# A change to a kernel

A Trainium2 kernel in raw Bass. Each change is traced through the code before it is run; then its result is given, and at the end why.

## The inputs

From the reference program:

~~~python
kernel_name = 'mk_sandwich_d1_jaxref_r8_6a6fe5'
~~~

The reference program's inputs, by name, type and shape:

~~~text
L0_attn_x: float32 [4, 512, 128]
L0_attn_w_qkv: float32 [384, 128]
L0_attn_w_out: float32 [128, 128]
L0_ffn_router_w: float32 [128, 8]
L0_ffn_w1: float32 [8, 128, 128]
L0_ffn_w2: float32 [8, 128, 128]
L0_ffn_shared_gate_up: float32 [128, 256]
L0_ffn_shared_down: float32 [128, 128]
L0_ffn_shared_gate_w: float32 [128, 1]
~~~

## The kernel

This version passes the check below. Parts that the changes do not touch are left out, as marked.

~~~python
import math
from contextlib import ExitStack
import concourse.bass as bass
from concourse import mybir
F32 = mybir.dt.float32
F32R = mybir.dt.float32r
U32 = mybir.dt.uint32
ACT = mybir.ActivationFunctionType
ALU = mybir.AluOpType
AX = mybir.AxisListType
P = 128
B, T, D = 4, 512, 128
NT = T // P
HT = NT // 2
H, HD = 16, 8
G = 4
HG = H // G
KEYS = 64
KB = NT * KEYS
SNAKE = 23
E = 8
RC = E + 2
VW = 32
QSCALE = float(HD) ** -0.5
EPS = 1e-5
ADDED = 4
TANH = 4
MROW = 96
C_ID, C_SEL = 0, P
C_HM = C_SEL + G * 8 * 32
C_ONE = C_HM + HG
C_VM = C_ONE + G * HG
C_VB = C_VM + 2
C_IO = C_VB + VW
C_END = C_IO + E
def snake_parts():
    rows = T // SNAKE
    return rows - rows % 2, rows * SNAKE
def hidden_bank(n):
    if n == E + 4:
        return 1
    return 4 + n % 2 if n < E + 2 else (2, 4, 3)[(n - E - 2) % 3]
def output_bank(m, tile=0):
    if m == (E + 1) * B - 1 and tile >= HT:
        return 0
    return (3, 0)[m % 2] if m < E + 1 else 5 + (m - E - 1) % 3
def scalar_k(b, k):
    return k in ((-1, 1, 3) if b == B - 1 else (-1, 1, 3, 5))
def weighted(m, tiles=NT):
    b, k = m // (E + 1), m % (E + 1) - 1
    mine = [(c, j) for c in range(B) for j in range(-1, E) if scalar_k(c, j) == scalar_k(b, k)]
    return "yb" if scalar_k(b, k) else "ya", NT * mine.index((b, k)) + tiles
def made(b, k):
    if b == 0:
        return ("sh0", k + 2) if k < TANH else ("sh", k - TANH + 1)
    return "sh", E - TANH + (E + 1) * (b - 1) + k + 2
def program(nc, x, w_qkv, w_out, router_w, w1, w2, gate_up, down, gate_w, consts, out):
    rows, tail = snake_parts()
    with ExitStack() as ctx:
        def sb(name, shape, dt=F32):
            return ctx.enter_context(nc.sbuf_tensor(name, shape, dt))
        def sem(name):
            return ctx.enter_context(nc.semaphore(name))
        cst = sb("cst", [P, C_END])
        sel = sb("sel", [P, G, 8, 32], F32R)
        X = sb("X", [P, B, NT, D])
        XN = sb("XN", [P, 2, NT, D])
        xTh = sb("xTh", [P, T], F32R)
        xTl = sb("xTl", [P, T], F32R)
        wqkv_n = sb("wqkv_n", [P, 3, D])
        wqkvh = sb("wqkvh", [P, 3, D], F32R)
        wqkvl = sb("wqkvl", [P, 3, D], F32R)
        wout_n = sb("wout_n", [P, D])
        woT = sb("woT", [P, D])
        qch = sb("qch", [P, T], F32R)
        qcl = sb("qcl", [P, T], F32R)
        kch = sb("kch", [P, KB], F32R)
        kcl = sb("kcl", [P, KB], F32R)
        xkh = sb("xkh", [P, NT, P], F32R)
        xkl = sb("xkl", [P, NT, P], F32R)
        Qs = sb("Qs", [P, 2, G, T], F32R)
        Ks = sb("Ks", [P, G, KB], F32R)
        Kb = sb("Kb", [P, 2, G, NT, HG, KEYS], F32R)
        Vb = sb("Vb", [P, 2, NT, H // 2, VW])
        AVs = sb("AVs", [P, 2, 2 * P])
        kone = sb("kone", [P, G, HG, KEYS], F32R)
        negm = sb("negm", [P, 2, NT, H])
        Mq = sb("Mq", [P, 2, NT, P], F32R)
        Pr = sb("Pr", [P, 4, 4, P])
        rden = sb("rden", [P, 2, 2, H, 2])
        Y = sb("Y", [P, NT, D])
        O = sb("O", [P, 2, NT, D])
        oT = sb("oT", [P, T])
        TR = sb("TR", [P, B, NT, D])
        X3 = sb("X3", [P, NT, D])
        XH = sb("XH", [P, B, T], F32R)
        XL = sb("XL", [P, B, T], F32R)
# ... lines 98 to 100 left out
        w2n = sb("w2n", [P, E, D])
        gun = sb("gun", [P, 2, D])
        guh = sb("guh", [P, 2, D], F32R)
        gul = sb("gul", [P, 2, D], F32R)
        dwn = sb("dwn", [P, D])
        rwn = sb("rwn", [P, RC])
        rwh = sb("rwh", [P, RC], F32R)
        rwl = sb("rwl", [P, RC], F32R)
        hs0 = sb("hs0", [P, 4, T])
        th = XN[:].rearrange("p n t d -> p n (t d)")
        hs = Pr[:].rearrange("p n j q -> p n (j q)")
        acc = X
        Tm = sb("Tm", [P, 3, NT, D])
        FO = XN
        LG = sb("LG", [P, B, NT, RC])
        DL = sb("DL", [P, B, NT, E + 1])
        EX = sb("EX", [P, B, NT, E + 1])
        EZ = sb("EZ", [P, B, NT])
        PB = sb("PB", [P, B, NT, E])
        M8 = sb("M8", [P, B, NT, 8])
        I8 = sb("I8", [P, B, NT, 8], U32)
        EQ = sb("EQ", [P, B, 2, NT, E])
        CW = sb("CW", [P, B, NT, E])
        nmx = sb("nmx", [P, B, 3, NT])
        SG = sb("SG", [P, B, NT])
        mh = sb("mh", [P, B, NT])
        ST = sb("ST", [P, 4, B, NT, 6])
        MV = sb("MV", [P, 4, B, NT, 2])
        VE = sb("VE", [P, 4, B, NT])
        RS = sb("RS", [P, 4, B, NT])
        NM = sb("NM", [P, 4, B, NT])
# ... lines 132 to 134 left out
        ps = [ctx.enter_context(nc.psum_tensor(f"bank{i}", [P, 512], F32)) for i in range(8)]
        S1, S2 = ps[0:2], ps[2:4]
        PA, PBk = ps[4], ps[5]
        PC, PD = ps[6], ps[7]
        names = ("yz ld_cst ld_wqkv ld_wout ld_w1 ld_w2 ld_gu ld_dwn ld_rw "
                 "selr kones vones mzero nhalf_set base_set wT woT_ps wTh wTl woTr "
                 "w1hs w1ls guhs guls rwhs rwls rwz "
                 "xn xT_ps xh xl qc xk qh ql kc kh kl v_ps vb qs_ps qs_a qs_d ks_ps ks kb_d "
                 "s1 mx mq mT_ps mev_a mev_d s2 ex pv avc at rd on oT_ps oTs y tr x3n x3T_ps x3h x3l rt lg "
                 "nx dl ez sm pb m8 i8 eq cw sg "
                 "yc h th_s sh0 sh hp ys ya yb pa fa f1 f2 mh_s step").split()
        S = {n: sem(n) for n in names}
        ld_x = [sem(f"ld_x{b}") for b in range(B)]
        st, ag, ve, pw, nm = ([sem(f"{n}{k}") for k in range(4)] for n in ("st", "ag", "ve", "pw", "nm"))
        stored = [sem(f"stored{b}") for b in range(B)]
        ld_id, kdma = sem("ld_id"), sem("kdma")
        ident = cst[:, C_ID:C_ID + P]
        x_v = x.rearrange("b (t p) d -> b p t d", p=P)
        out_v = out.rearrange("b (t p) d -> b p t d", p=P)
        def bank(t, n, w=P):
            return t[:, 0:n * w].rearrange("p (n w) -> p n w", n=n)
        def y_bank(b):
            return PA if b + 1 < B - 1 else S1[0]
        def x3_bank(b):
            return PA if b + 2 < B - 1 else S1[1]
        def s2_bank(n):
            return n % 2 if n < 8 * (B - 1) else 0
        def snake(src, dst):
            s = src[:, 0:rows * SNAKE].rearrange("p (r two c) -> p r two c", two=2, c=SNAKE)
            d = dst[:, 0:rows * SNAKE].rearrange("p (r two c) -> p r two c", two=2, c=SNAKE)
            return [(s[:, :, 0], d[:, :, 0]), (s[:, :, 1, ::-1], d[:, :, 1]), (src[:, tail:T], dst[:, tail:T])]
        def wait_made(engine, b, k):
            name, value = made(b, k)
            engine.wait_ge(S[name], value)
        def wait_weighted(engine, m):
            name, value = weighted(m)
            engine.wait_ge(S[name], value)
        block = ctx.enter_context(nc.Block())
        @block.sync
        def _(sp):
# ... lines 175 to 178 left out
            for b in range(2, B):
                sp.dma_start(X[:, b], x_v[b]).then_inc(ld_x[b], 16)
            sp.dma_start(rwn[:, 0:E], router_w).then_inc(S["ld_rw"], 16)
            sp.dma_start(rwn[:, E:E + 1], gate_w).then_inc(S["ld_rw"], 16)
            sp.dma_start(gun[:], gate_up.rearrange("d (c f) -> d c f", c=2)).then_inc(S["ld_gu"], 16)
            sp.dma_start(w1n[:], w1.rearrange("e d f -> d e f")).then_inc(S["ld_w1"], 16)
# ... lines 185 to 187 left out
            for u in range(2):
                for s in range(NT):
                    sp.dma_start(Kb[MROW:P, u, :, s].bitcast(F32), kone[MROW:P].bitcast(F32)).then_inc(kdma, 16)
            for b in range(B - 1):
                sp.wait_ge(S["f2"], NT * (b + 1))
# ... lines 193 to 200 left out
        def _(pool):
            nc.gpsimd.memset(nhalf[:], -0.5).then_inc(S["nhalf_set"], 1)
            nc.gpsimd.memset(base[:, :, 0:E], math.e).then_inc(S["base_set"], 1)
            nc.gpsimd.memset(base[:, :, E:E + 1], 1 / math.e).then_inc(S["base_set"], 1)
            nc.gpsimd.memset(rwn[:, E + 1:RC], 0.0).then_inc(S["rwz"], 1)
            nc.gpsimd.memset(Mq[:].bitcast(F32), 0.0).then_inc(S["mzero"], 1)
            def w_low(lo, full, hi, hs_, n, signal):
                pool.wait_ge(hs_, n)
                nc.gpsimd.tensor_tensor(lo, full, hi.bitcast(F32), ALU.subtract).then_inc(signal, 1)
            def key_columns(b):
                if b >= 1:
                    pool.wait_ge(S["v_ps"], b)
                for to, src, done in ((xkh, xTh, "xh"), (xkl, xTl, "xl")):
                    pool.wait_ge(S[done], 3 * (b + 1))
                    nc.gpsimd.tensor_copy(
                        to[:].rearrange("p s (two k) -> p s two k", two=2),
                        src[:, 0:T:2].rearrange("p (s k) -> p s k", s=NT).unsqueeze(2)
                        .to_broadcast([P, NT, 2, KEYS])).then_inc(S["xk"], 1)
            def router_exp(b):
                pool.wait_ge(S["base_set"], 2)
                pool.wait_ge(S["dl"], 2 * (b + 1))
                nc.gpsimd.tensor_tensor(EX[:, b], base[:], DL[:, b], ALU.pow).then_inc(S["ez"], 2)
            def powers(k, b):
                pool.wait_ge(ve[k], b + 1)
                if k == 0 and b == 0:
                    pool.wait_ge(S["nhalf_set"], 1)
                nc.gpsimd.tensor_tensor(RS[:, k, b], VE[:, k, b], nhalf[:], ALU.pow).then_inc(pw[k], 1)
            powers(0, 0)
            powers(0, 1)
            key_columns(0)
            powers(0, 2)
            key_columns(1)
            powers(0, 3)
            w_low(rwl[:], rwn[:], rwh[:], S["rwhs"], 1, S["rwls"])
            w_low(gul[:], gun[:], guh[:], S["guhs"], 1, S["guls"])
            def add_weighted(b):
                for j in (1, 2) if b < B - 1 else (1,):
                    pool.wait_ge(S["yb"], weighted((E + 1) * b + 2 * j + 2)[1])
                    if j == 2:
                        pool.wait_ge(S["pa"], 2 * b + 1)
                    nc.gpsimd.tensor_tensor(Tm[:, 0], Tm[:, 0], Tm[:, j], ALU.add).then_inc(S["pa"], 1)
            for i in range(B):
                if i >= 1:
                    powers(1, i - 1)
                if i + 2 < B:
                    key_columns(i + 2)
                if i >= 1:
                    powers(2, i - 1)
                if i == B - 1:
                    add_weighted(0)
                if i == 0:
                    w_low(w1l[:], w1n[:], w1h[:], S["w1hs"], 1, S["w1ls"])
            router_exp(B - 2)
            for b in range(B - 1):
# ... lines 255 to 261 left out
            for h in range(2):
                pool.wait_ge(ve[3], B + h)
                nc.gpsimd.tensor_tensor(RS[:, 3, B - 1, HT * h:HT * (h + 1)], VE[:, 3, B - 1, HT * h:HT * (h + 1)],
                                        nhalf[:, 0:HT], ALU.pow).then_inc(pw[3], 1)
        @block.tensor
        def _(pe):
            mm, tp = nc.tensor.matmul, nc.tensor.transpose
            def weights_T():
                pe.wait_ge(ld_id, 16)
                pe.wait_ge(S["ld_wqkv"], 16)
                for c in range(3):
                    i = tp(PC[:, c * P:(c + 1) * P], wqkv_n[:, c], ident)
                i.then_inc(S["wT"], 1)
                pe.wait_ge(S["ld_wout"], 16)
                tp(PD[:, 0:P], wout_n[:], ident).then_inc(S["woT_ps"], 1)
            def warm_up(n, width=T):
                for _ in range(n):
                    mm(S1[0][:, 0:width], Y[:, 0], Y[:].rearrange("p t d -> p (t d)")[:, 0:width], start=True, stop=True)
            def x_T(b):
                if b >= 1:
                    pe.wait_ge(S["qs_a"], 3 * b)
                if b >= 3:
                    pe.wait_ge(S["yc"], b - 2)
                for t in range(NT):
                    pe.wait_ge(S["xn"], NT * b + t + 1)
                    i = tp(PA[:, t * P:(t + 1) * P], XN[:, b % 2, t], ident)
                i.then_inc(S["xT_ps"], 1)
            def split3(out_, wh, wl, vh, vl):
                mm(out_, wh, vh, start=True, stop=False)
                mm(out_, wl, vh, start=False, stop=False)
                return mm(out_, wh, vl, start=False, stop=True)
            def qkv(b):
                pe.wait_ge(S["xh"], 3 * (b + 1))
                pe.wait_ge(S["xl"], 3 * (b + 1))
                if b == 0:
                    pe.wait_ge(S["wTh"], 1)
                    pe.wait_ge(S["wTl"], 1)
                else:
                    pe.wait_ge(S["vb"], 2 * b)
                split3(PBk[:], wqkvh[:, 0], wqkvl[:, 0], xTh[:], xTl[:]).then_inc(S["qc"], 1)
                split3(PA[:, 0:KB], wqkvh[:, 1], wqkvl[:, 1], xTh[:, 0:T:2], xTl[:, 0:T:2]).then_inc(S["kc"], 1)
            def select_k(b):
                if b == 0:
                    pe.wait_ge(S["selr"], 1)
                pe.wait_ge(S["kh"], b + 1)
                pe.wait_ge(S["kl"], b + 1)
                for half in range(2):
                    if half == 1:
                        pe.wait_ge(S["qh"], b + 1)
                        pe.wait_ge(S["ql"], b + 1)
                    for g in (0, 1):
                        o = (PA, PBk)[half][0:MROW, g * KB:(g + 1) * KB]
                        mm(o, sel[:, 2 * half + g, 4:7], kch[:], start=True, stop=False)
                        i = mm(o, sel[:, 2 * half + g, 5:8], kcl[:], start=False, stop=True)
                    i.then_inc(S["ks_ps"], 1)
            def select_q(b, g):
                if g < 2:
                    pe.wait_ge(S["ks"], 2 * b + g + 1)
                else:
                    pe.wait_ge(S["qs_a"], 3 * b + g - 1)
                o = (PA, PBk)[g % 2][0:MROW, :]
                mm(o, sel[:, g, 0:3], qch[:], start=True, stop=False)
                mm(o, sel[:, g, 2:5], qcl[:], start=False, stop=True).then_inc(S["qs_ps"], 1)
            def values(b):
                pe.wait_ge(S["qs_d"], b + 1)
                pe.wait_ge(S["xk"], 2 * b + 2)
                for s in range(NT):
                    o = PBk[:, s * P:(s + 1) * P]
                    mm(o, xkh[:, s], wqkvh[:, 2], start=True, stop=False)
                    mm(o, xkh[:, s], wqkvl[:, 2], start=False, stop=False)
                    i = mm(o, xkl[:, s], wqkvh[:, 2], start=False, stop=True)
                i.then_inc(S["v_ps"], 1)
            def scores_q(b, s, halves=(0, 1)):
                for half in halves:
                    n = (b * NT + s) * 2 + half
                    if half == 0:
                        pe.wait_ge(S["qs_a"], 3 * b + 2)
                        pe.wait_ge(S["kb_d"], HG * (b + 1))
                    else:
                        pe.wait_ge(S["qs_a"], 3 * b + 3)
                        pe.wait_ge(S["qs_d"], b + 1)
                    if n >= 2:
                        pe.wait_ge(S["mx"], n - 1)
                    for j in range(2):
                        g = 2 * half + j
                        i = mm(S1[n % 2][:, j * 256:(j + 1) * 256], Qs[0:MROW, b % 2, g, s * P:(s + 1) * P],
                               Kb[0:MROW, b % 2, g, s], start=True, stop=True)
                    i.then_inc(S["s1"], 1)
            def max_T(b):
                pe.wait_ge(S["mq"], 2 * (b + 1))
                if b >= 1:
                    pe.wait_ge(S["avc"], NT * b)
                for s in range(NT):
                    i = tp(PC[:, s * P:(s + 1) * P], Mq[:, b % 2, s].bitcast(F32), ident)
                i.then_inc(S["mT_ps"], 1)
# ... lines 357 to 370 left out
            def attend(b, s):
                if s == 0:
                    pe.wait_ge(S["mev_a"], 2 * b + 2)
                if NT * b + s >= 1:
                    pe.wait_ge(S["avc"], NT * b + s)
                pe.wait_ge(S["vb"], 2 * (b + 1))
                pe.wait_ge(S["vones"], 2)
                for half in range(2):
# ... lines 379 to 384 left out
            def attend_T(b, s):
                pe.wait_ge(S["avc"], NT * b + s + 1)
                if s == 0 and b >= 1:
                    pe.wait_ge(S["oTs"], b)
                if s == 2:
                    pe.wait_ge(S["on"], 2 * b + 1)
                for half in range(2):
                    c = (s % 2) * 2 * P + half * P
                    i = tp(PD[:, c:c + P], AVs[:, s % 2, half * P:(half + 1) * P], ident)
                i.then_inc(S["at"], 1)
            def output_T(b):
                pe.wait_ge(S["on"], 2 * (b + 1))
                for s in range(NT):
                    i = tp(PD[:, s * P:(s + 1) * P], O[:, b % 2, s], ident)
                i.then_inc(S["oT_ps"], 1)
            def project(b):
                pe.wait_ge(S["oTs"], b + 1)
                if b == 0:
                    pe.wait_ge(S["woTr"], 1)
                if b < B - 2:
                    pe.wait_ge(S["qs_a"], 3 * (b + 3))
                elif b < B - 1:
                    pe.wait_ge(S["mx"], 8 * B)
                else:
                    wait_weighted(pe, E - 1)
                for s in range(NT):
                    i = mm(y_bank(b)[:, s * P:(s + 1) * P], oT[:, s * P:(s + 1) * P], woT[:], start=True, stop=True)
                i.then_inc(S["y"], 1)
            def moe_in(b):
                pe.wait_ge(S["x3n"], NT * (b + 1))
                if b < B - 3:
                    pe.wait_ge(S["yc"], b + 2)
                else:
                    pe.wait_ge(S["mx"], 8 * B)
                if b == B - 1:
                    wait_made(pe, 1, 0)
                for s in range(NT):
                    i = tp(x3_bank(b)[:, s * P:(s + 1) * P], X3[:, s], ident)
                i.then_inc(S["x3T_ps"], 1)
            def router(b):
                pe.wait_ge(S["x3h"], b + 1)
                pe.wait_ge(S["x3l"], b + 1)
                pe.wait_ge(S["rwhs"], 1)
                pe.wait_ge(S["rwls"], 1)
                for s in range(NT):
                    xh, xl = XH[:, b, s * P:(s + 1) * P], XL[:, b, s * P:(s + 1) * P]
                    o = x3_bank(b)[:, s * RC:(s + 1) * RC]
                    mm(o, xh, rwh[:], start=True, stop=False)
                    mm(o, xh, rwl[:], start=False, stop=False)
                    i = mm(o, xl, rwh[:], start=False, stop=True)
                i.then_inc(S["rt"], 1)
            pe.wait_ge(S["yz"], 1)
            warm_up(2)
            weights_T()
            warm_up(1, 256)
            x_T(0)
# ... lines 441 to 490 left out
                attend(i, 3)
                attend_T(i, 3)
            def hidden(n, wh, wl, b):
                if b == 0:
                    if n == 0:
                        pe.wait_ge(S["vb"], 2 * B)
                        pe.wait_ge(S["qs_a"], 3 * B)
                        pe.wait_ge(S["yc"], B - 2)
                        pe.wait_ge(S["lg"], B - 3)
                    elif n == 3:
                        pe.wait_ge(S["hp"], 1)
                    elif n >= 2:
                        wait_made(pe, 0, max(n - 4, -1))
                elif n < E + 5:
# ... lines 505 to 508 left out
                    else:
                        pe.wait_ge(S["lg"], B - 1)
                elif n == E + 7:
                    wait_weighted(pe, E)
                else:
# ... lines 514 to 516 left out
                    else:
                        wait_made(pe, c, max(m - 2, -1))
                split3(ps[hidden_bank(n)][:], wh, wl, XH[:, b], XL[:, b]).then_inc(S["h"], 1)
            def outputs(n, lhs, w):
                if n < E + 1:
# ... lines 522 to 539 left out
            def gate(b):
                hidden((E + 2) * b, guh[:, 0], gul[:, 0], b)
            def up(b):
                hidden((E + 2) * b + 1, guh[:, 1], gul[:, 1], b)
            def expert_h(b, e):
                hidden((E + 2) * b + 2 + e, w1h[:, e], w1l[:, e], b)
            def shared_o(b):
                pe.wait_ge(S["hp"], b + 1)
                outputs((E + 1) * b, (hs0 if b == 0 else hs)[:, 3], dwn[:])
            def expert_o(b, e):
                wait_made(pe, b, e)
                outputs((E + 1) * b + 1 + e, (hs0 if b == 0 else hs)[:, e % 3], w2n[:, e])
# ... lines 552 to 618 left out
        def _(act):
            A = nc.scalar.activation
            act.dma_start(X[:, 0], x_v[0]).then_inc(ld_x[0], 16)
            act.dma_start(cst[:, 0:P], consts[:, 0:P]).then_inc(ld_id, 16)
            def normalise_x(b):
                act.wait_ge(nm[0], b + 1)
                act.wait_ge(ld_x[b], 16)
                if b >= 2:
                    act.wait_ge(S["xT_ps"], b - 1)
                for t in range(NT):
                    A(XN[:, b % 2, t], X[:, b, t], ACT.Identity, scale=RS[:, 0, b, t:t + 1],
                      bias=NM[:, 0, b, t:t + 1]).then_inc(S["xn"], 1)
            def x_high(b):
                act.wait_ge(S["xT_ps"], b + 1)
                if b >= 1:
                    act.wait_ge(S["kc"], b)
                    act.wait_ge(S["xk"], 2 * b)
                for s_, d_ in snake(PA, xTh):
                    A(d_, s_, ACT.Copy).then_inc(S["xh"], 1)
            def max_rows(b):
                act.wait_ge(S["mT_ps"], b + 1)
                if b >= 2:
                    act.wait_ge(S["s2"], 8 * (b - 1))
                for g in range(2):
                    A(Qs[MROW:P, b % 2, g], PC[MROW:P, 0:T], ACT.Copy).then_inc(S["mev_a"], 1)
            def qk_high(b):
                act.wait_ge(S["qc"], b + 1)
                if b >= 1:
                    act.wait_ge(S["qs_ps"], G * b)
                A(qch[:], PBk[:], ACT.Copy, scale=QSCALE).then_inc(S["qh"], 1)
                act.wait_ge(S["kc"], b + 1)
                if b >= 1:
                    act.wait_ge(S["ks_ps"], 2 * b)
                A(kch[:], PA[:, 0:KB], ACT.Copy).then_inc(S["kh"], 1)
            def o_copy(b):
                act.wait_ge(S["oT_ps"], b + 1)
                if b >= 1:
                    act.wait_ge(S["y"], b)
                A(oT[:], PD[:], ACT.Copy).then_inc(S["oTs"], 1)
            def y_copy(b):
                act.wait_ge(S["y"], b + 1)
                if b >= 1:
                    act.wait_ge(S["tr"], NT * b)
                A(Y[:], bank(y_bank(b), NT), ACT.Copy).then_inc(S["yc"], 1)
            def q_rows(b, g):
                if b >= 2:
                    act.wait_ge(S["s2"], 8 * (b - 1))
                act.wait_ge(S["qs_ps"], G * b + g + 1)
                A(Qs[0:MROW, b % 2, g], (PA, PBk)[g % 2][0:MROW, :], ACT.Copy).then_inc(S["qs_a"], 1)
            def k_rows(b, half):
                act.wait_ge(S["ks_ps"], 2 * b + half + 1)
                if b >= 1:
                    act.wait_ge(S["kb_d"], HG * b)
                A(Ks[0:MROW, 2 * half:2 * half + 2], (PA, PBk)[half][0:MROW, :].rearrange(
                    "p (g n) -> p g n", g=2), ACT.Copy).then_inc(S["ks"], 1)
            def v_blocks(b):
                act.wait_ge(S["v_ps"], b + 1)
                if b == 0:
                    act.wait_ge(S["vones"], 2)
                if b >= 2:
                    act.wait_ge(S["pv"], NT * (b - 1))
                v = PBk[:].rearrange("p (j two c) -> p j two c", two=2, c=HD)
                o = Vb[:, b % 2].rearrange("p s j c -> p (s j) c")
                for j in range(2):
                    A(o[:, :, j * HD:(j + 1) * HD], v[:, :, j], ACT.Copy,
                      scale=cst[:, C_VM + j:C_VM + j + 1]).then_inc(S["vb"], 1)
            def attended(b, s):
                n = NT * b + s
                act.wait_ge(S["pv"], n + 1)
                if n >= 2:
                    act.wait_ge(S["at"], n - 1)
                A(AVs[:, s % 2], PC[:, (s % 2) * 2 * P:(s % 2 + 1) * 2 * P], ACT.Copy).then_inc(S["avc"], 1)
            def exps(b, s, halves=(0, 1)):
                for half in halves:
                    n = (b * NT + s) * 2 + half
                    act.wait_ge(S["s2"], n + 1)
                    if n >= 4:
                        act.wait_ge(S["pv"], (n - 4) // 2 + 1)
                    A(Pr[:, n % 4], bank(S2[s2_bank(n)], 4), ACT.Exp).then_inc(S["ex"], 1)
            def normalise_3(b, tiles=range(NT)):
                act.wait_ge(nm[2], b + 1)
                if b >= 1:
                    act.wait_ge(S["x3T_ps"], b)
                for t in tiles:
                    A(X3[:, t], TR[:, b, t], ACT.Identity, scale=RS[:, 2, b, t:t + 1],
                      bias=NM[:, 2, b, t:t + 1]).then_inc(S["x3n"], 1)
            def x3_high(b):
                act.wait_ge(S["x3T_ps"], b + 1)
                A(XH[:, b], x3_bank(b)[:], ACT.Copy).then_inc(S["x3h"], 1)
            def router_exp(b):
                act.wait_ge(S["dl"], 2 * (b + 1))
                A(EX[:, b, :, 0:E], DL[:, b, :, 0:E], ACT.Exp).then_inc(S["ez"], 1)
                A(EX[:, b, :, E:E + 1], DL[:, b, :, E:E + 1], ACT.Exp, scale=-1.0).then_inc(S["ez"], 1)
# ... lines 712 to 714 left out
            act.wait_ge(S["wT"], 1)
            A(wqkvh[:], bank(PC, 3), ACT.Copy).then_inc(S["wTh"], 1)
            x_high(0)
            act.wait_ge(S["woT_ps"], 1)
            A(woT[:], PD[:, 0:P], ACT.Copy).then_inc(S["woTr"], 1)
            act.wait_ge(S["ld_cst"], 16)
            A(kone[MROW:P], cst[MROW:P, C_ONE:C_ONE + G * HG].rearrange("p (g h) -> p g h", g=G).unsqueeze(3)
              .to_broadcast([P - MROW, G, HG, KEYS]), ACT.Copy).then_inc(S["kones"], 1)
            qk_high(0)
            k_rows(0, 0)
            k_rows(0, 1)
            for g in range(G - 1):
                q_rows(0, g)
            normalise_x(1)
            v_blocks(0)
            x_high(1)
            act.wait_ge(S["ld_rw"], 32)
            act.wait_ge(S["rwz"], 1)
            A(rwh[:], rwn[:], ACT.Copy).then_inc(S["rwhs"], 1)
            act.wait_ge(S["ld_gu"], 16)
            A(guh[:], gun[:], ACT.Copy).then_inc(S["guhs"], 1)
            qk_high(1)
            k_rows(1, 0)
            k_rows(1, 1)
            act.wait_ge(S["ld_w1"], 16)
            A(w1h[:], w1n[:], ACT.Copy).then_inc(S["w1hs"], 1)
            normalise_x(2)
            for i in range(B - 1):
# ... lines 743 to 775 left out
            def tanh(k):
                n, m = (0, 0) if k < 0 else (k + 2, k + 1)
                act.wait_ge(S["h"], n + 1)
                if m == 0:
                    act.wait_ge(S["s2"], 8 * (B - 1))
                if m >= 2:
                    act.wait_ge(S["sh0"], m - 1)
                A(th[:, m % 2], ps[hidden_bank(n)][:], ACT.Tanh, scale=0.5).then_inc(S["th_s"], 1)
# ... lines 784 to 812 left out
            def finish_out(b, t0=0, t1=NT):
                act.wait_ge(S["mh_s"], 2 * (b + 1) + (2 if t0 else 0))
                if b >= 2:
                    act.wait_ge(stored[b - 2], 16)
                for t in range(t0, t1):
                    act.wait_ge(S["f1"], NT * b + t + 1)
                    A(FO[:, b % 2, t], acc[:, b, t], ACT.Identity, bias=mh[:, b, t:t + 1]).then_inc(S["f2"], 1)
# ... lines 820 to 872 left out
        def _(dve):
            V = nc.vector
            steps = [0]
            def link(ins):
                steps[0] += 1
                ins.then_inc(S["step"], 1)
                dve.wait_ge(S["step"], steps[0])
            def stats(k, b, tiles, t0=0, t1=NT):
                for t in range(t0, t1):
                    V.bn_stats(ST[:, k, b, t], tiles[t]).then_inc(st[k], 1)
                for t in range(t0, t1):
                    dve.wait_ge(st[k], NT * b + t + 1)
                    V.bn_aggr(MV[:, k, b, t], ST[:, k, b, t]).then_inc(ag[k], 1)
                dve.wait_ge(ag[k], NT * b + t1)
                V.tensor_scalar(VE[:, k, b, t0:t1], MV[:, k, b, t0:t1, 1], EPS, None, ALU.add).then_inc(ve[k], 1)
            def neg_mean(k, b):
                dve.wait_ge(pw[k], b + 1)
                V.scalar_tensor_tensor(out=NM[:, k, b], in0=MV[:, k, b, :, 0], scalar=-1.0, in1=RS[:, k, b],
                                       op0=ALU.mult, op1=ALU.mult).then_inc(nm[k], 1)
            def stats_x(b):
                dve.wait_ge(ld_x[b], 16)
                stats(0, b, [X[:, b, t] for t in range(NT)])
            def x_low(b):
                dve.wait_ge(S["xh"], 3 * (b + 1))
                if b >= 1:
                    dve.wait_ge(S["kc"], b)
                    dve.wait_ge(S["xk"], 2 * b)
                for (s_, d_), (_, h_) in zip(snake(PA, xTl), snake(PA, xTh)):
                    V.tensor_tensor(d_, s_, h_.bitcast(F32), ALU.subtract).then_inc(S["xl"], 1)
            def qk_low(b):
                dve.wait_ge(S["qh"], b + 1)
                V.scalar_tensor_tensor(out=qcl[:], in0=PBk[:], scalar=QSCALE, in1=qch[:].bitcast(F32),
                                       op0=ALU.mult, op1=ALU.subtract).then_inc(S["ql"], 1)
                dve.wait_ge(S["kh"], b + 1)
                V.tensor_tensor(kcl[:], PA[:, 0:KB], kch[:].bitcast(F32), ALU.subtract).then_inc(S["kl"], 1)
            def k_blocks(b):
                dve.wait_ge(S["ks"], 2 * b + 2)
                if b >= 2:
                    dve.wait_ge(S["s2"], 8 * (b - 1))
                for h in range(HG):
                    V.tensor_scalar(Kb[0:MROW, b % 2, :, :, h].rearrange("p g s k -> p (g s) k"),
                                    Ks[0:MROW].bitcast(F32).rearrange("p g (s k) -> p (g s) k", k=KEYS),
                                    cst[0:MROW, C_HM + h:C_HM + h + 1], None, ALU.mult).then_inc(S["kb_d"], 1)
            def max_rows(b):
                dve.wait_ge(S["mev_a"], 2 * b + 1)
                if b >= 2:
                    dve.wait_ge(S["s2"], 8 * (b - 1))
                V.tensor_copy(Qs[MROW:P, b % 2, 2:4], Qs[MROW:P, b % 2, 0:1].bitcast(F32)
                              .to_broadcast([P - MROW, 2, T])).then_inc(S["mev_d"], 1)
            def q_rows(b):
                if b >= 2:
                    dve.wait_ge(S["s2"], 8 * (b - 1))
                dve.wait_ge(S["qs_ps"], G * b + G)
                V.tensor_copy(Qs[0:MROW, b % 2, G - 1], PBk[0:MROW, :]).then_inc(S["qs_d"], 1)
            def maxima(b, s):
                for half in range(2):
                    n = (b * NT + s) * 2 + half
                    dve.wait_ge(S["s1"], n + 1)
                    V.tensor_reduce(negm[:, b % 2, s, 8 * half:8 * half + 8], bank(S1[n % 2], 8, KEYS), AX.X,
                                    ALU.max, negate=True).then_inc(S["mx"], 1)
            def max_split(b):
                dve.wait_ge(S["mx"], 8 * (b + 1))
                if b == 0:
                    dve.wait_ge(S["mzero"], 1)
                V.tensor_copy(Mq[:, b % 2, :, MROW:MROW + H], negm[:, b % 2]).then_inc(S["mq"], 1)
                dve.wait_ge(S["mq"], 2 * b + 1)
                V.tensor_tensor(Mq[:, b % 2, :, MROW + H:P], negm[:, b % 2],
                                Mq[:, b % 2, :, MROW:MROW + H].bitcast(F32), ALU.subtract).then_inc(S["mq"], 1)
            def divide(b, c):
                dve.wait_ge(S["at"], NT * b + 2 * c + 2)
                o = PD[:].rearrange("p (j w) -> p j w", w=VW)
                V.reciprocal(rden[:, b % 2, c], o[:, :, 2 * HD:2 * HD + 2]).then_inc(S["rd"], 1)
                dve.wait_ge(S["rd"], 2 * b + c + 1)
                V.tensor_tensor(O[:, b % 2, 2 * c:2 * c + 2].rearrange("p s (j two d) -> p (s j) two d", two=2, d=HD),
                                o[:, :, 0:2 * HD].rearrange("p j (two d) -> p j two d", two=2),
                                rden[:, b % 2, c].unsqueeze(3).to_broadcast([P, H, 2, HD]),
                                ALU.mult).then_inc(S["on"], 1)
            def residual(b):
                dve.wait_ge(S["yc"], b + 1)
                stats(1, b, [Y[:, t] for t in range(NT)])
            def residual2(b):
                neg_mean(1, b)
                for t in range(NT):
                    V.scalar_tensor_tensor(out=TR[:, b, t], in0=Y[:, t], scalar=RS[:, 1, b, t:t + 1],
                                           in1=X[:, b, t], op0=ALU.mult, op1=ALU.add).then_inc(S["tr"], 1)
                dve.wait_ge(S["tr"], NT * (b + 1))
                stats(2, b, [TR[:, b, t] for t in range(NT)])
            def x3_low(b):
                dve.wait_ge(S["x3h"], b + 1)
                V.tensor_tensor(XL[:, b], x3_bank(b)[:], XH[:, b].bitcast(F32), ALU.subtract).then_inc(S["x3l"], 1)
            def route(b):
                dve.wait_ge(S["rt"], b + 1)
                V.tensor_copy(LG[:, b], bank(x3_bank(b), NT, RC)).then_inc(S["lg"], 1)
                dve.wait_ge(S["lg"], b + 1)
                V.tensor_reduce(nmx[:, b, 0], LG[:, b, :, 0:E], AX.X, ALU.max, negate=True).then_inc(S["nx"], 1)
                dve.wait_ge(S["nx"], b + 1)
                V.tensor_tensor(DL[:, b, :, 0:E], LG[:, b, :, 0:E], nmx[:, b, 0].unsqueeze(2).to_broadcast([P, NT, E]),
                                ALU.add).then_inc(S["dl"], 1)
                V.tensor_copy(DL[:, b, :, E:E + 1], LG[:, b, :, E:E + 1]).then_inc(S["dl"], 1)
            def route2(b):
                def wide(a):
                    return a.unsqueeze(2).to_broadcast([P, NT, E])
                dve.wait_ge(S["ez"], 2 * (b + 1))
                V.tensor_scalar(EZ[:, b], EX[:, b, :, E], 1.0, None, ALU.add).then_inc(S["sm"], 1)
                link(V.tensor_reduce(nmx[:, b, 1], EX[:, b, :, 0:E], AX.X, ALU.add))
                dve.wait_ge(S["sm"], b + 1)
# ... lines 979 to 1002 left out
            dve.wait_ge(S["wTh"], 1)
            V.tensor_tensor(wqkvl[:], bank(PC, 3), wqkvh[:].bitcast(F32), ALU.subtract).then_inc(S["wTl"], 1)
            x_low(0)
            neg_mean(0, 1)
# ... lines 1007 to 1009 left out
            for u in range(2):
                V.tensor_copy(Vb[:, u].rearrange("p s j c -> p (s j) c"), cst[:, C_VB:C_VB + VW].unsqueeze(1)
                              .to_broadcast([P, NT * H // 2, VW])).then_inc(S["vones"], 1)
            k_blocks(0)
            stats_x(2)
# ... lines 1015 to 1053 left out
            def accumulate(b, k):
# ... lines 1055 to 1061 left out
                for t in range(NT):
                    name, value = weighted(n - k + before, t + 1)
                    dve.wait_ge(S[name], value)
                    V.scalar_tensor_tensor(out=acc[:, b, t], in0=ps[output_bank(n)][:, t * P:(t + 1) * P],
                                           scalar=CW[:, b, t, k:k + 1], in1=acc[:, b, t],
                                           op0=ALU.mult, op1=ALU.add).then_inc(S["ya"], 1)
            def add_other(b):
                dve.wait_ge(S["pa"], 2 * (b + 1) - (b == B - 1))
                dve.wait_ge(S["ya"], weighted((E + 1) * b + (ADDED if b == B - 1 else E - 1) + 1)[1])
                V.tensor_tensor(acc[:, b], acc[:, b], Tm[:, 0], ALU.add).then_inc(S["fa"], 1)
            def norm_out(b):
                dve.wait_ge(S["ya"], weighted((E + 1) * b + E)[1])
                dve.wait_ge(S["fa"], b + 1)
                stats(3, b, [acc[:, b, t] for t in range(NT)])
            def last_expert():
                b, k, n = B - 1, E - 1, (E + 1) * B - 1
                dve.wait_ge(S["ya"], weighted(n - 1)[1])
                for h in range(2):
                    dve.wait_ge(S["ys"], n + 1 + h)
                    for t in range(HT * h, HT * (h + 1)):
                        V.scalar_tensor_tensor(out=acc[:, b, t], in0=ps[output_bank(n, t)][:, t * P:(t + 1) * P],
                                               scalar=CW[:, b, t, k:k + 1], in1=acc[:, b, t],
                                               op0=ALU.mult, op1=ALU.add).then_inc(S["ya"], 1)
                    dve.wait_ge(S["ya"], weighted(n, HT * (h + 1))[1])
                    stats(3, b, [acc[:, b, t] for t in range(NT)], HT * h, HT * (h + 1))
            def finish(b, t0=0, t1=NT):
                done = 2 * b + (2 if t0 else 0)
                dve.wait_ge(pw[3], b + (2 if t0 else 1))
                V.tensor_tensor(mh[:, b, t0:t1], MV[:, 3, b, t0:t1, 0], RS[:, 3, b, t0:t1],
                                ALU.mult).then_inc(S["mh_s"], 1)
                for t in range(t0, t1):
                    V.scalar_tensor_tensor(out=acc[:, b, t], in0=acc[:, b, t], scalar=RS[:, 3, b, t:t + 1],
                                           in1=TR[:, b, t], op0=ALU.mult, op1=ALU.add).then_inc(S["f1"], 1)
                    if t == t0:
                        dve.wait_ge(S["mh_s"], done + 1)
                        V.tensor_tensor(mh[:, b, t0:t1], NM[:, 1, b, t0:t1], mh[:, b, t0:t1],
                                        ALU.subtract).then_inc(S["mh_s"], 1)
            def silu_0(k):
                n, m = (0, 0) if k < 0 else (k + 2, k + 1)
                dve.wait_ge(S["th_s"], m + 1)
                if k >= 3:
                    dve.wait_ge(S["ys"], k - 1)
                V.scalar_tensor_tensor(out=hs0[:, k % 3 if k >= 0 else 3], in0=th[:, m % 2], scalar=1.0,
                                       in1=ps[hidden_bank(n)][:], op0=ALU.add, op1=ALU.mult).then_inc(S["sh0"], 1)
            def gated(b):
                n = (E + 2) * b + 1
                dve.wait_ge(S["h"], n + 1)
                wait_made(dve, b, -1)
                h_ = (hs0 if b == 0 else hs)[:, 3]
                V.scalar_tensor_tensor(out=h_, in0=h_, scalar=0.5 if b == 0 else 1.0, in1=ps[hidden_bank(n)][:],
                                       op0=ALU.mult, op1=ALU.mult).then_inc(S["hp"], 1)
# ... lines 1113 to 1188 left out
        half = (p // KEYS == j).astype(np.float32)
# ... lines 1190 to 1193 left out
_INS = ["L0_attn_x", "L0_attn_w_qkv", "L0_attn_w_out", "L0_ffn_router_w", "L0_ffn_w1", "L0_ffn_w2",
        "L0_ffn_shared_gate_up", "L0_ffn_shared_down", "L0_ffn_shared_gate_w"]
def kernel(**inputs):
# ... lines 1197 to 1202 left out
    for n, a in named:
        arrays[f"in_{n}"] = a
        args.append(nc.dram_tensor(f"in_{n}", a.shape, mybir.dt.from_np(a.dtype), kind="ExternalInput").ap())
    out = nc.dram_tensor("out", (B, T, D), F32, kind="ExternalOutput").ap()
# ... lines 1207 to 1210 left out
~~~

## The check

Each version is built for the chip and then run in the instruction-level simulator with its race detector on. The run must end, and the outputs must be finite and agree with the reference within bounds. A version can fail by a data race, a semaphore race, a deadlock, NaN or inf, wrong values, a read of memory that it has not written, or a refusal by the build. The simulator fills memory that was never written with NaN and refuses most reads of bytes that still belong to an earlier tile.

## Change 1, to the kernel above

~~~diff
--- before.py
+++ after.py
@@ -76,8 +76,7 @@
         qcl = sb("qcl", [P, T], F32R)
         kch = sb("kch", [P, KB], F32R)
         kcl = sb("kcl", [P, KB], F32R)
-        xkh = sb("xkh", [P, NT, P], F32R)
-        xkl = sb("xkl", [P, NT, P], F32R)
+        vT = sb("vT", [P, NT, 2, KEYS])
         Qs = sb("Qs", [P, 2, G, T], F32R)
         Ks = sb("Ks", [P, G, KB], F32R)
         Kb = sb("Kb", [P, 2, G, NT, HG, KEYS], F32R)
@@ -104,8 +103,7 @@
         gul = sb("gul", [P, 2, D], F32R)
         dwn = sb("dwn", [P, D])
         rwn = sb("rwn", [P, RC])
-        rwh = sb("rwh", [P, RC], F32R)
-        rwl = sb("rwl", [P, RC], F32R)
+        rws = sb("rws", [P, 2, RC], F32R)
         hs0 = sb("hs0", [P, 4, T])
         th = XN[:].rearrange("p n t d -> p n (t d)")
         hs = Pr[:].rearrange("p n j q -> p n (j q)")
@@ -139,7 +137,7 @@
         names = ("yz ld_cst ld_wqkv ld_wout ld_w1 ld_w2 ld_gu ld_dwn ld_rw "
                  "selr kones vones mzero nhalf_set base_set wT woT_ps wTh wTl woTr "
                  "w1hs w1ls guhs guls rwhs rwls rwz "
-                 "xn xT_ps xh xl qc xk qh ql kc kh kl v_ps vb qs_ps qs_a qs_d ks_ps ks kb_d "
+                 "xn xT_ps xh xl qc vt vtd qh ql kc kh kl v_ps vb qs_ps qs_a qs_d ks_ps ks kb_d "
                  "s1 mx mq mT_ps mev_a mev_d s2 ex pv avc at rd on oT_ps oTs y tr x3n x3T_ps x3h x3l rt lg "
                  "nx dl ez sm pb m8 i8 eq cw sg "
                  "yc h th_s sh0 sh hp ys ya yb pa fa f1 f2 mh_s step").split()
@@ -207,15 +205,6 @@
             def w_low(lo, full, hi, hs_, n, signal):
                 pool.wait_ge(hs_, n)
                 nc.gpsimd.tensor_tensor(lo, full, hi.bitcast(F32), ALU.subtract).then_inc(signal, 1)
-            def key_columns(b):
-                if b >= 1:
-                    pool.wait_ge(S["v_ps"], b)
-                for to, src, done in ((xkh, xTh, "xh"), (xkl, xTl, "xl")):
-                    pool.wait_ge(S[done], 3 * (b + 1))
-                    nc.gpsimd.tensor_copy(
-                        to[:].rearrange("p s (two k) -> p s two k", two=2),
-                        src[:, 0:T:2].rearrange("p (s k) -> p s k", s=NT).unsqueeze(2)
-                        .to_broadcast([P, NT, 2, KEYS])).then_inc(S["xk"], 1)
             def router_exp(b):
                 pool.wait_ge(S["base_set"], 2)
                 pool.wait_ge(S["dl"], 2 * (b + 1))
@@ -227,11 +216,9 @@
                 nc.gpsimd.tensor_tensor(RS[:, k, b], VE[:, k, b], nhalf[:], ALU.pow).then_inc(pw[k], 1)
             powers(0, 0)
             powers(0, 1)
-            key_columns(0)
             powers(0, 2)
-            key_columns(1)
             powers(0, 3)
-            w_low(rwl[:], rwn[:], rwh[:], S["rwhs"], 1, S["rwls"])
+            w_low(rws[:, 1], rwn[:], rws[:, 0], S["rwhs"], 1, S["rwls"])
             w_low(gul[:], gun[:], guh[:], S["guhs"], 1, S["guls"])
             def add_weighted(b):
                 for j in (1, 2) if b < B - 1 else (1,):
@@ -242,8 +229,6 @@
             for i in range(B):
                 if i >= 1:
                     powers(1, i - 1)
-                if i + 2 < B:
-                    key_columns(i + 2)
                 if i >= 1:
                     powers(2, i - 1)
                 if i == B - 1:
@@ -296,15 +281,17 @@
                 if b == 0:
                     pe.wait_ge(S["wTh"], 1)
                     pe.wait_ge(S["wTl"], 1)
-                else:
+                split3(PA[:, 0:KB], wqkvh[:, 1], wqkvl[:, 1], xTh[:, 0:T:2], xTl[:, 0:T:2]).then_inc(S["kc"], 1)
+                split3(PA[:, KB:2 * KB], wqkvh[:, 2], wqkvl[:, 2], xTh[:, 0:T:2], xTl[:, 0:T:2]).then_inc(S["vt"], 1)
+                if b >= 1:
                     pe.wait_ge(S["vb"], 2 * b)
                 split3(PBk[:], wqkvh[:, 0], wqkvl[:, 0], xTh[:], xTl[:]).then_inc(S["qc"], 1)
-                split3(PA[:, 0:KB], wqkvh[:, 1], wqkvl[:, 1], xTh[:, 0:T:2], xTl[:, 0:T:2]).then_inc(S["kc"], 1)
             def select_k(b):
                 if b == 0:
                     pe.wait_ge(S["selr"], 1)
                 pe.wait_ge(S["kh"], b + 1)
                 pe.wait_ge(S["kl"], b + 1)
+                pe.wait_ge(S["vtd"], b + 1)
                 for half in range(2):
                     if half == 1:
                         pe.wait_ge(S["qh"], b + 1)
@@ -324,12 +311,8 @@
                 mm(o, sel[:, g, 2:5], qcl[:], start=False, stop=True).then_inc(S["qs_ps"], 1)
             def values(b):
                 pe.wait_ge(S["qs_d"], b + 1)
-                pe.wait_ge(S["xk"], 2 * b + 2)
                 for s in range(NT):
-                    o = PBk[:, s * P:(s + 1) * P]
-                    mm(o, xkh[:, s], wqkvh[:, 2], start=True, stop=False)
-                    mm(o, xkh[:, s], wqkvl[:, 2], start=False, stop=False)
-                    i = mm(o, xkl[:, s], wqkvh[:, 2], start=False, stop=True)
+                    i = tp(PBk[:, s * P:(s + 1) * P], vT[:, s].rearrange("p two k -> p (two k)"), ident)
                 i.then_inc(S["v_ps"], 1)
             def scores_q(b, s, halves=(0, 1)):
                 for half in halves:
@@ -428,10 +411,9 @@
                 pe.wait_ge(S["rwls"], 1)
                 for s in range(NT):
                     xh, xl = XH[:, b, s * P:(s + 1) * P], XL[:, b, s * P:(s + 1) * P]
-                    o = x3_bank(b)[:, s * RC:(s + 1) * RC]
-                    mm(o, xh, rwh[:], start=True, stop=False)
-                    mm(o, xh, rwl[:], start=False, stop=False)
-                    i = mm(o, xl, rwh[:], start=False, stop=True)
+                    o = x3_bank(b)[:, 2 * s * RC:2 * (s + 1) * RC]
+                    mm(o, xh, rws[:].rearrange("p two c -> p (two c)"), start=True, stop=False)
+                    i = mm(o[:, 0:RC], xl, rws[:, 0], start=False, stop=True)
                 i.then_inc(S["rt"], 1)
             pe.wait_ge(S["yz"], 1)
             warm_up(2)
@@ -631,8 +613,7 @@
             def x_high(b):
                 act.wait_ge(S["xT_ps"], b + 1)
                 if b >= 1:
-                    act.wait_ge(S["kc"], b)
-                    act.wait_ge(S["xk"], 2 * b)
+                    act.wait_ge(S["qc"], b)
                 for s_, d_ in snake(PA, xTh):
                     A(d_, s_, ACT.Copy).then_inc(S["xh"], 1)
             def max_rows(b):
@@ -642,14 +623,19 @@
                 for g in range(2):
                     A(Qs[MROW:P, b % 2, g], PC[MROW:P, 0:T], ACT.Copy).then_inc(S["mev_a"], 1)
             def qk_high(b):
+                act.wait_ge(S["kc"], b + 1)
+                if b >= 1:
+                    act.wait_ge(S["ks_ps"], 2 * b)
+                A(kch[:], PA[:, 0:KB], ACT.Copy).then_inc(S["kh"], 1)
+                act.wait_ge(S["vt"], b + 1)
+                if b >= 1:
+                    act.wait_ge(S["v_ps"], b)
+                A(vT[:], PA[:, KB:2 * KB].rearrange("p (s k) -> p s k", s=NT).unsqueeze(2)
+                  .to_broadcast([P, NT, 2, KEYS]), ACT.Copy).then_inc(S["vtd"], 1)
                 act.wait_ge(S["qc"], b + 1)
                 if b >= 1:
                     act.wait_ge(S["qs_ps"], G * b)
                 A(qch[:], PBk[:], ACT.Copy, scale=QSCALE).then_inc(S["qh"], 1)
-                act.wait_ge(S["kc"], b + 1)
-                if b >= 1:
-                    act.wait_ge(S["ks_ps"], 2 * b)
-                A(kch[:], PA[:, 0:KB], ACT.Copy).then_inc(S["kh"], 1)
             def o_copy(b):
                 act.wait_ge(S["oT_ps"], b + 1)
                 if b >= 1:
@@ -730,7 +716,7 @@
             x_high(1)
             act.wait_ge(S["ld_rw"], 32)
             act.wait_ge(S["rwz"], 1)
-            A(rwh[:], rwn[:], ACT.Copy).then_inc(S["rwhs"], 1)
+            A(rws[:, 0], rwn[:], ACT.Copy).then_inc(S["rwhs"], 1)
             act.wait_ge(S["ld_gu"], 16)
             A(guh[:], gun[:], ACT.Copy).then_inc(S["guhs"], 1)
             qk_high(1)
@@ -895,16 +881,15 @@
             def x_low(b):
                 dve.wait_ge(S["xh"], 3 * (b + 1))
                 if b >= 1:
-                    dve.wait_ge(S["kc"], b)
-                    dve.wait_ge(S["xk"], 2 * b)
+                    dve.wait_ge(S["qc"], b)
                 for (s_, d_), (_, h_) in zip(snake(PA, xTl), snake(PA, xTh)):
                     V.tensor_tensor(d_, s_, h_.bitcast(F32), ALU.subtract).then_inc(S["xl"], 1)
             def qk_low(b):
+                dve.wait_ge(S["kh"], b + 1)
+                V.tensor_tensor(kcl[:], PA[:, 0:KB], kch[:].bitcast(F32), ALU.subtract).then_inc(S["kl"], 1)
                 dve.wait_ge(S["qh"], b + 1)
                 V.scalar_tensor_tensor(out=qcl[:], in0=PBk[:], scalar=QSCALE, in1=qch[:].bitcast(F32),
                                        op0=ALU.mult, op1=ALU.subtract).then_inc(S["ql"], 1)
-                dve.wait_ge(S["kh"], b + 1)
-                V.tensor_tensor(kcl[:], PA[:, 0:KB], kch[:].bitcast(F32), ALU.subtract).then_inc(S["kl"], 1)
             def k_blocks(b):
                 dve.wait_ge(S["ks"], 2 * b + 2)
                 if b >= 2:
@@ -962,7 +947,8 @@
                 V.tensor_tensor(XL[:, b], x3_bank(b)[:], XH[:, b].bitcast(F32), ALU.subtract).then_inc(S["x3l"], 1)
             def route(b):
                 dve.wait_ge(S["rt"], b + 1)
-                V.tensor_copy(LG[:, b], bank(x3_bank(b), NT, RC)).then_inc(S["lg"], 1)
+                V.tensor_reduce(LG[:, b], x3_bank(b)[:, 0:2 * NT * RC].rearrange("p (s two c) -> p s c two", s=NT, two=2),
+                                AX.X, ALU.add).then_inc(S["lg"], 1)
                 dve.wait_ge(S["lg"], b + 1)
                 V.tensor_reduce(nmx[:, b, 0], LG[:, b, :, 0:E], AX.X, ALU.max, negate=True).then_inc(S["nx"], 1)
                 dve.wait_ge(S["nx"], b + 1)
~~~

### Trace

1. The diff, hunk by hunk.
- Buffers: `xkh`, `xkl` go and `vT` [P, 4, 2, 64] F32 comes. `rwh`, `rwl` become `rws` [P, 2, 10].
- Semaphores: `xk` is replaced by `vt` and `vtd`.
- Pool: `key_columns` and its calls go. `w_low` now targets `rws[:, 1]`.
- PE `qkv`: K goes to PA[0:256], then V transposed to PA[256:512], then Q to PBk. The `vb` wait moves before Q.
- PE `select_k`: gains a `vtd` wait. `values` becomes four transposes of `vT`.
- PE `router`: one 20-column matmul plus one 10-column matmul per tile.
- ACT: `x_high` waits on `qc`. `qk_high` does K, then the `vT` copy, then Q. The write of `rws[:, 0]` is renamed.
- DVE: `x_low` waits on `qc`. `qk_low` does K, then Q. `route` reduces pairs.

2. Does the new V have the right values? `split3(PA[:, KB:2 * KB], wqkvh[:, 2], wqkvl[:, 2], xTh[:, 0:T:2], ...)` gives features on partitions and 256 key columns. The ACT copy repeats each 64-key block, so `vT[:, s]` is 128 columns. The transpose gives [repeated keys, features], the same shape and order as the old `xkh[:, s]` product. Input and `ident` are F32 and the PSUM output is F32. The operands are legal and the values agree.

3. Who writes `vT` before it is read? `values(b)` waits only for `qs_d` >= b+1. That needs `qs_ps` 4b+4, so it comes after `select_k(b)`, which waits for `vtd` >= b+1. For b=0 that is `vtd` 1. The overwrite at b=1 waits for `v_ps` >= 1 and at b=3 for `v_ps` >= 3. Reads and overwrites of `vT` are ordered.

4. Is xTh or xTl overwritten while in use? `x_high(1)` waits for `qc` >= 1. Q is now last in `qkv(0)`, and the Trainium skill's TensorE page has matmuls complete in program order. K and V reads are therefore finished. The Pool reads of xTh are gone, so dropping `xk` loses nothing. At b=3, `qc` >= 3 does the same job.

5. Are K and V in PA safe against the x transpose? `qkv(b)` waits for `xh` and `xl` >= 3(b+1), which are the last ACT and DVE readers of PA. PBk is guarded by `vb` >= 2b before Q. `select_k` overwrites all of PA[0:512] in half 0, after `kh`, `kl` and `vtd`. The byte overlaps are covered.

6. Do the reorderings deadlock? On trip 0, PE issues K, V, Q without needing ACT in between. ACT takes `kc`, `vt`, `qc` in that order, and DVE takes `kh`, `qh`. At b=1, PE waits for `vb` >= 2 before Q. ACT runs `v_blocks(0)` before `x_high(1)` and `qk_high(1)`, so `v_ps` >= 1 is met too. Later trips stand in left-out loops, but each new wait is on a value that the same b's flow already needs. No cycle shows.

7. Router: per tile, `o` is 20 columns, tile 3 ending at column 80. The first matmul starts the group and sets bits on all 20. The second adds `xl*rwh` to the first 10. The next tile's start clears the bank's bits but not its data, and the earlier tile is already complete. No `stop=True` matmul writes columns 10 to 19, but `last_mm` has no effect on the chip. `route` adds the two halves over the innermost `two` and writes [P, 4, 10]. `rws[:, 1]` and `rws[:, 0]` are written before `rwls` and `rwhs`, which `router` awaits. The sum is the same three products.

8. Does any engine now touch bank PA while PE writes it? PE issues:
`split3(PA[:, 0:KB], ...).then_inc(S["kc"], 1)`
`split3(PA[:, KB:2 * KB], ...).then_inc(S["vt"], 1)`
with no wait between. ACT does `act.wait_ge(S["kc"], b + 1)` and then `A(kch[:], PA[:, 0:KB], ...)`. At b=0 the ACT read needs only `kc` = 1, reached when the third K matmul ends. Three more 256-column matmuls to the same bank follow directly. The columns differ (bytes 0-1023 against 1024-2047), but PA is one 2 KiB bank and both use all 128 partitions. The Trainium skill's PSUM page says a TensorE write and a ScalarE read in one bank and quadrant at once collide even at disjoint columns, and that guarding must be by bank.

9. Could an earlier wait hold ACT until `vt`? For b=0 ACT does the weight copies, `x_high(0)`, the `woT` and `kone` copies, then `qk_high(0)`. Those might delay ACT in time, but none is tied to `vt`. For b=1, `ks_ps` >= 2 and `rwhs`/`guhs` work precede it, and again nothing names `vt`. In the printed lines no order shows on any trip b=0..3.

10. A second pair: `kh` releases DVE's `V.tensor_tensor(kcl[:], PA[:, 0:KB], ...)`. ACT meanwhile runs `A(vT[:], PA[:, KB:2 * KB]...)` once `vt` arrives. Neither waits for the other. The PSUM page counts ScalarE read against VectorE read on one bank as a collision. Before the change, the next ACT read of PA, `k_rows`, waited for `ks_ps`, and so for `kl`. That protection does not cover the new ACT read.

11. Is this a habit of the remaining code? Printed neighbours separate by bank: `select_k` puts its halves in PA and PBk, `attend` waits for `avc` before reusing PC, `attend_T` waits for `on` at s=2, and `output_bank` sends the last expert's later tiles to bank 0. The new K/V sharing stands apart from them.

12. Space: `vT` is 2048 bytes per partition against 4096 removed, and `rws` equals the old pair. No growth.

13. Weighing: values, lifetimes and progress hold up. The unordered PE write against ACT read of bank PA comes first, in the first `qkv`, with the ACT/DVE read pair right behind it. The bytes are disjoint, so a checker that looked at bytes only would let it through. The check counts PSUM bank conflicts, so the forecast is a data race on PA.

Verdict before the run: it fails with a data race (chance of passing: 27 in 100).

### Result

The version failed with a data race.

~~~text
PsumBankConflict: PSUM bank conflict (core 0): Activation READ(bank4) and the earlier PE WRITE(bank4) both use PSUM bank 4, partitions 0-31, and nothing orders them: the earlier instruction is PE instruction #18 and engine Activation is only synchronized with PE instructions through #15.
Prior Instruction I-189 :  PE Matmult out=[dt.float32@bank4_set+256:[[512, 128], [1, 256]]] in=[dt.float32r@xTl_set:[[512, 128], [2, 256]], dt.float32r@wqkvh_set+256:[[384, 128], [1, 128]]] start_tensor_calc=False stop_tensor_calc=True tile_size=(128, 128) tile_position=(0, 0)  update:S[vt]++1
Current Instruction I-1542 : ACT Activation wait:S[kc]>=1 out=[dt.float32r@kch_set:[[256, 128], [1, 256]]] in=[dt.float32@bank4_set:[[512, 128], [1, 256]], 0, 1, 0] func=ActivationFunctionType.Copy  update:S[kh]++1
~~~

## Trying a fix

Steps 8 and 10 each found a pair. The message's bank 4 is `PA`: PE instruction #18, `I-189`, is the last V matmul, while `kc` >= 1 synchronises Activation only through #15. Draining `vT` before `kch`, behind `vt`, supplies one order for both pairs.

~~~diff
--- before.py
+++ after.py
@@ -624,8 +624,4 @@
                     A(Qs[MROW:P, b % 2, g], PC[MROW:P, 0:T], ACT.Copy).then_inc(S["mev_a"], 1)
             def qk_high(b):
-                act.wait_ge(S["kc"], b + 1)
-                if b >= 1:
-                    act.wait_ge(S["ks_ps"], 2 * b)
-                A(kch[:], PA[:, 0:KB], ACT.Copy).then_inc(S["kh"], 1)
                 act.wait_ge(S["vt"], b + 1)
                 if b >= 1:
@@ -633,4 +629,8 @@
                 A(vT[:], PA[:, KB:2 * KB].rearrange("p (s k) -> p s k", s=NT).unsqueeze(2)
                   .to_broadcast([P, NT, 2, KEYS]), ACT.Copy).then_inc(S["vtd"], 1)
+                act.wait_ge(S["kc"], b + 1)
+                if b >= 1:
+                    act.wait_ge(S["ks_ps"], 2 * b)
+                A(kch[:], PA[:, 0:KB], ACT.Copy).then_inc(S["kh"], 1)
                 act.wait_ge(S["qc"], b + 1)
                 if b >= 1:
~~~

The wait on `vt` puts both ACT reads of `PA` after all six K and V matmuls. `kh` now follows both ACT reads, so the DVE read for `kcl` cannot meet either. PE sends `vt` without needing `kh`, so no cycle appears, and no buffer grows. What remains is the left-out loops and the router group, whose columns 10 to 19 no `stop=True` matmul writes; the first fault may hide an objection there. Chance of passing: 82 in 100.

The patched version passed the check.

The run confirms that no bank conflict remains in the simulator and that the router group passes; the patched version was not run on a chip. The patch cures the fault for both reader pairs. It gives up the overlap of the `kch` copy with the V matmuls, and `kh` and the `kcl` subtraction now also stand behind the `vT` copy and its `v_ps` wait. The change's layout and transposes stay.

## Why change 1 failed

The Trainium skill's PSUM page supplies the rule: accesses of two engines to one bank and quadrant need an order, whichever bytes they touch. Before the change, K was alone in `PA` and was issued last, so the next PE write there was `select_k`, behind `kh` and `kl`.

A chip would be exposed too: the page measured TensorE-write against ScalarE-read at disjoint columns raising `PSUM_COLLISION`, and says that colliding readers mostly get wrong data. Whether this timing overlaps there is not run.

The trace in hindsight. The forecast was right. Step 8 decided it, with the reported pair; step 9 rightly found no wait on `vt` ahead of the copy.
Step 11 is false in "Printed neighbours separate by bank": `attended` reads PC in halves, and `attend` keeps order by `pe.wait_ge(S["avc"], NT * b + s)`, a wait and not another bank.
Step 9's "on any trip b=0..3" and step 6's later trips rest on left-out lines for the call order of later batches; the message settles only the first.
Step 10's DVE/ACT pair was really unordered. The patched version orders it by putting the `vT` copy ahead of the `kch` copy that raises `kh`; no run reported it.

To carry over. When a change packs a second matmul result into a PSUM bank whose first result has its own semaphore, check that each read by another engine is ordered against both writes, either after the write or finished before it starts, and that readers on two engines are ordered with each other wherever they share a quadrant, even at disjoint columns.
